# Direct on-chip hand-over of the first group's softmax shift rows from the bound-shift phase to attention, with the semaphores and load order around it

A Trainium2 kernel in raw Bass, reviewed for correctness before it was run.

## The reference

~~~python
import numpy as np
import jax
import jax.numpy as jnp
def _softmax(x, axis=-1):
    return jax.nn.softmax(x, axis=axis)
def _gelu(x):
    return jax.nn.gelu(x, approximate=True)
def _silu(x):
    return jax.nn.silu(x)
def _sigmoid(x):
    return jax.nn.sigmoid(x)
def _layernorm(x, axis=-1, eps=1e-05):
    m = jnp.mean(x, axis=axis, keepdims=True)
    v = jnp.var(x, axis=axis, keepdims=True)
    return (x - m) / jnp.sqrt(v + eps)
def _scatter_add(tgt, idx, src, axis=0):
    return tgt.at[idx].add(src)
def _segment_sum(src, seg, n):
    return jax.ops.segment_sum(src, seg, n)
kernel_name = 'mk_macaron_d1_jaxref_r8_f73259'
def setup_inputs(seed: int=0):
    np.random.seed(seed)
    _w = jnp.asarray
    def _L0_attn_setup():
        import jax, jax.numpy as jnp
        import numpy as np
        import math
        DIM = 128
        NUM_HEADS = 16
        HEAD_DIM = DIM // NUM_HEADS
        MAX_BIAS = 8.0
        SCALE = HEAD_DIM ** (-0.5)
        def _alibi_slopes(n):
            def pow2(n):
                start = 2.0 ** (-2.0 ** (-(math.log2(n) - 3)))
                return [start * start ** i for i in range(n)]
            if math.log2(n).is_integer():
                return pow2(n)
            c = 2 ** math.floor(math.log2(n))
            return pow2(c) + _alibi_slopes(2 * c)[0::2][:n - c]
        def _rotate_half(t):
            t1, t2 = jnp.split(t, 2, axis=-1)
            return jnp.concatenate([-t2, t1], axis=-1)
        key = jax.random.key(seed)
        k1, k2, k3, k4 = jax.random.split(key, 4)
        B, N, C = (2, 256, DIM)
        x = jax.random.normal(k1, (B, N, C), dtype=jnp.float32)
        qkv_w = jax.random.normal(k2, (3 * C, C), dtype=jnp.float32) * C ** (-0.5)
        proj_w = jax.random.normal(k3, (C, C), dtype=jnp.float32) * C ** (-0.5)
        proj_b = jax.random.normal(k4, (C,), dtype=jnp.float32) * 0.01
        slopes = jnp.asarray(np.array(_alibi_slopes(NUM_HEADS), dtype=np.float32))
        return {'x': x, 'qkv_w': qkv_w, 'proj_w': proj_w, 'proj_b': proj_b, 'slopes': slopes}
    _L0_attn_in = _L0_attn_setup()
    def _L0_ffn_setup():
        import jax, jax.numpy as jnp
        import numpy as np
        DIM = 128
        LATENT = 64
        INTER = 64
        SHARED = 512
        E = 8
        TOPK = 2
        NGROUP = 2
        TOPKG = 1
        NORM_TOPK = True
        SCALE = 1.0
        B, S = (2, 128)
        def relu2(x):
            r = jnp.maximum(x, 0.0)
            return r * r
        key = jax.random.key(seed)
        ks = jax.random.split(key, 8)
        def w(k, shape, std=0.02):
            return jax.random.normal(k, shape, dtype=jnp.float32) * std
        return {'x': jax.random.normal(ks[0], (B, S, DIM), dtype=jnp.float32), 'gate': w(ks[1], (E, DIM)), 'corr_bias': jnp.zeros((E,), jnp.float32), 'w1': w(ks[2], (E, INTER, LATENT)), 'w2': w(ks[3], (E, LATENT, INTER)), 'fc1_w': w(ks[4], (LATENT, DIM)), 'fc2_w': w(ks[5], (DIM, LATENT)), 'up_w': w(ks[6], (SHARED, DIM)), 'down_w': w(ks[7], (DIM, SHARED))}
    _L0_ffn_in = _L0_ffn_setup()
    _d = {'L0_attn_x': _L0_attn_in['x'], 'L0_attn_qkv_w': _L0_attn_in['qkv_w'], 'L0_attn_proj_w': _L0_attn_in['proj_w'], 'L0_attn_proj_b': _L0_attn_in['proj_b'], 'L0_attn_slopes': _L0_attn_in['slopes'], 'L0_ffn_gate': _L0_ffn_in['gate'], 'L0_ffn_corr_bias': _L0_ffn_in['corr_bias'], 'L0_ffn_w1': _L0_ffn_in['w1'], 'L0_ffn_w2': _L0_ffn_in['w2'], 'L0_ffn_fc1_w': _L0_ffn_in['fc1_w'], 'L0_ffn_fc2_w': _L0_ffn_in['fc2_w'], 'L0_ffn_up_w': _L0_ffn_in['up_w'], 'L0_ffn_down_w': _L0_ffn_in['down_w']}
    _x0 = _d['L0_attn_x']
    _d['L0_attn_x'] = jax.random.normal(jax.random.fold_in(jax.random.key(seed), 1), (4, 1024, 128), dtype=_x0.dtype)
    del _x0
    return _d
def reference(L0_attn_x, L0_attn_qkv_w, L0_attn_proj_w, L0_attn_proj_b, L0_attn_slopes, L0_ffn_gate, L0_ffn_corr_bias, L0_ffn_w1, L0_ffn_w2, L0_ffn_fc1_w, L0_ffn_fc2_w, L0_ffn_up_w, L0_ffn_down_w):
    def _L0_attn_ref(x, qkv_w, proj_w, proj_b, slopes):
        import jax, jax.numpy as jnp
        import numpy as np
        import math
        DIM = 128
        NUM_HEADS = 16
        HEAD_DIM = DIM // NUM_HEADS
        MAX_BIAS = 8.0
        SCALE = HEAD_DIM ** (-0.5)
        def _alibi_slopes(n):
            def pow2(n):
                start = 2.0 ** (-2.0 ** (-(math.log2(n) - 3)))
                return [start * start ** i for i in range(n)]
            if math.log2(n).is_integer():
                return pow2(n)
            c = 2 ** math.floor(math.log2(n))
            return pow2(c) + _alibi_slopes(2 * c)[0::2][:n - c]
        def _rotate_half(t):
            t1, t2 = jnp.split(t, 2, axis=-1)
            return jnp.concatenate([-t2, t1], axis=-1)
        B, N, C = x.shape
        H, D = (NUM_HEADS, HEAD_DIM)
        qkv = (x @ qkv_w.T).reshape(B, N, 3, H, D).transpose(2, 0, 3, 1, 4)
        q, k, v = (qkv[0], qkv[1], qkv[2])
        inv_freq = 1.0 / 10000.0 ** (jnp.arange(0, D, 2, dtype=jnp.float32) / D)
        freqs = jnp.arange(N, dtype=jnp.float32)[:, None] * inv_freq[None, :]
        sin = jnp.tile(jnp.sin(freqs), (1, 2))
        cos = jnp.tile(jnp.cos(freqs), (1, 2))
        q = q * cos + _rotate_half(q) * sin
        k = k * cos + _rotate_half(k) * sin
        attn = jnp.einsum('bhqd,bhkd->bhqk', q, k) * SCALE
        pos = jnp.arange(N, dtype=jnp.float32)
        diff = pos[None, :] - pos[:, None]
        diff = jnp.where(diff > 0, 0.0, diff)
        alibi = diff[None, :, :] * slopes[:, None, None] * MAX_BIAS
        attn = attn + alibi[None]
        w = jax.nn.softmax(attn, axis=-1)
        out = jnp.einsum('bhqk,bhkd->bhqd', w, v)
        out = out.transpose(0, 2, 1, 3).reshape(B, N, C)
        return out @ proj_w.T + proj_b
    def _L0_ffn_ref(x, gate, corr_bias, w1, w2, fc1_w, fc2_w, up_w, down_w):
        import jax, jax.numpy as jnp
        import numpy as np
        DIM = 128
        LATENT = 64
        INTER = 64
        SHARED = 512
        E = 8
        TOPK = 2
        NGROUP = 2
        TOPKG = 1
        NORM_TOPK = True
        SCALE = 1.0
        B, S = (2, 128)
        def relu2(x):
            r = jnp.maximum(x, 0.0)
            return r * r
        Bv, Sv, D = x.shape
        xf = x.reshape(-1, D)
        N = xf.shape[0]
        scores = jax.nn.sigmoid(xf.astype(jnp.float32) @ gate.T)
        sfc = scores + corr_bias
        gs = E // NGROUP
        if NGROUP > 1:
            group_scores = jax.lax.top_k(sfc.reshape(N, NGROUP, gs), 2)[0].sum(-1)
            gidx = jax.lax.top_k(group_scores, TOPKG)[1]
            gmask = jnp.zeros((N, NGROUP), sfc.dtype).at[jnp.arange(N)[:, None], gidx].set(1.0)
            smask = jnp.repeat(gmask, gs, axis=1)
            sfc = jnp.where(smask > 0, sfc, 0.0)
        sel = jax.lax.top_k(sfc, TOPK)[1]
        top_scores = jnp.take_along_axis(scores, sel, axis=1)
        if NORM_TOPK:
            top_scores = top_scores / (top_scores.sum(-1, keepdims=True) + 1e-20)
        flat = sel.reshape(-1)
        perm = jnp.argsort(flat, stable=True)
        sorted_eid = flat[perm]
        scores_sorted = top_scores.reshape(-1)[perm]
        tok = perm // TOPK
        lat = xf @ fc1_w.T
        xs = lat[tok]
        out = jnp.zeros_like(xs)
        for e in range(E):
            he = relu2(xs @ w1[e].T) @ w2[e].T
            out = jnp.where((sorted_eid == e)[:, None], he, out)
        out = out * scores_sorted[:, None]
        comb = jnp.zeros((N, LATENT), out.dtype).at[tok].add(out)
        routed = comb @ fc2_w.T * SCALE
        shared = relu2(xf @ up_w.T) @ down_w.T
        return (routed + shared).reshape(Bv, Sv, D)
    x = L0_attn_x
    x = x + 0.5 * _L0_ffn_ref(_layernorm(x, axis=-1), L0_ffn_gate, L0_ffn_corr_bias, L0_ffn_w1, L0_ffn_w2, L0_ffn_fc1_w, L0_ffn_fc2_w, L0_ffn_up_w, L0_ffn_down_w)
    x = x + _L0_attn_ref(_layernorm(x, axis=-1), L0_attn_qkv_w, L0_attn_proj_w, L0_attn_proj_b, L0_attn_slopes)
    x = x + 0.5 * _L0_ffn_ref(_layernorm(x, axis=-1), L0_ffn_gate, L0_ffn_corr_bias, L0_ffn_w1, L0_ffn_w2, L0_ffn_fc1_w, L0_ffn_fc2_w, L0_ffn_up_w, L0_ffn_down_w)
    return x
_drawn_inputs = setup_inputs
def setup_inputs(seed=0):
    import zlib
    import numpy as np
    out = dict(_drawn_inputs(seed))
    spreads = {'L0_ffn_corr_bias': (0.0, 0.8)}
    factors = {'L0_attn_proj_b': 5.595,
     'L0_ffn_gate': 8.0,
     'L0_ffn_w1': 8.0,
     'L0_ffn_w2': 8.0,
     'L0_ffn_fc1_w': 8.0,
     'L0_ffn_fc2_w': 8.0,
     'L0_ffn_down_w': 3.131}
    for name, (base, spread) in spreads.items():
        noise = np.random.default_rng([zlib.crc32(name.encode()), seed]).standard_normal(out[name].shape)
        drawn = base * np.exp(spread * noise) if base else spread * noise
        out[name] = jnp.asarray(drawn.astype(out[name].dtype))
    for name, factor in factors.items():
        out[name] = (out[name] * factor).astype(out[name].dtype)
    return out
~~~

## The kernel before

This version passed the check below.

Parts that the change does not touch are left out, as marked.

~~~python
from contextlib import ExitStack
import numpy as np
import concourse.bass as bass
from concourse import mybir
F32 = mybir.dt.float32
F32R = mybir.dt.float32r
BF16 = mybir.dt.bfloat16
ALU = mybir.AluOpType
ACT = mybir.ActivationFunctionType
AX = mybir.AxisListType
P = 128
BATCH, SEQ, DIM = 4, 1024, 128
HEADS = 16
HD = DIM // HEADS
HALF = HD // 2
EXPERTS, LATENT, INTER, SHARED = 8, 64, 64, 512
GROUPS = 2
PER_GROUP = EXPERTS // GROUPS
HIDDEN = SHARED + EXPERTS * INTER
HT = HIDDEN // P
ST = SHARED // P
CHUNK = 512
TILES = CHUNK // P
CHUNKS = BATCH * SEQ // CHUNK
HALVES = SEQ // CHUNK
GH = 4
HG = HEADS // GH
NGRP = BATCH * HG
KT = SEQ // P
PARTS = 3
VW = HD + 1
EPS = 1e-5
SCALE = HD ** -0.5
QK_ROWS = PARTS * PARTS * HD
SHIFT_ROW = QK_ROWS
PLAIN_K = SHIFT_ROW + PARTS
BIAS_ROW = 96
BIAS_ROWS = PARTS + KT * PARTS + PARTS
FULL_K = BIAS_ROW + BIAS_ROWS
SHIFT_LIMIT = 32.0
SLOTS = 3
PSTEPS = 4
FILL_FROM = 8
UNITS = KT * GH
ROUTE_STEPS = 15
QKV_COL = P
ROT_COL = QKV_COL + 3 * DIM
IN_COL = ROT_COL + 2 * DIM
W_COLS = IN_COL + HIDDEN
class Chunk:
    def __init__(self, pair, k):
# ... lines 52 to 54 left out
        self.half = k % 2
        self.seen = self.batch + 1
        self.loads_ahead = not (isinstance(self.n, int) and self.n + 2 >= CHUNKS)
        self.at_least = self.n if isinstance(pair, int) else 2 + k
    def next(self, by=1):
        return Chunk(self.pair, self.k + by)
# ... lines 61 to 70 left out
def shape_constants():
# ... lines 72 to 78 left out
    block, r = pos // P, pos % P
    part = np.arange(BIAS_ROWS) % PARTS
    kside, qside = np.zeros((BIAS_ROWS, SEQ)), np.zeros((BIAS_ROWS, SEQ))
    kside[:PARTS], qside[:PARTS] = r, 1.0
    for j in range(KT):
        at = PARTS * (1 + j)
        kside[at:at + PARTS] = P * (block - j)
        qside[at:at + PARTS] = block == j
    kside[-PARTS:], qside[-PARTS:] = 1.0, -r
    c["biasrows"] = np.stack([qside, kside], 1).astype(np.float32)
    sel = np.zeros((BIAS_ROWS, 2, 4), np.float32)
    for row in range(BIAS_ROWS):
        last = row >= BIAS_ROWS - PARTS
        sel[row, 0, 3 if last else part[row]] = 1.0
        sel[row, 1, part[row] if last else 3] = 1.0
    c["biassel"] = sel.reshape(BIAS_ROWS, 8)
    key, query = np.arange(P)[:, None], np.arange(P)[None, :]
# ... lines 96 to 101 left out
def program(nc, io, consts, out):
    ctx = ExitStack()
    with ctx:
        def sb(name, shape, dt=F32):
            return ctx.enter_context(nc.sbuf_tensor(name, shape, dt))
        def sem(name):
            return ctx.enter_context(nc.semaphore(name))
        x1_dram = nc.dram_tensor("x1_scratch", [BATCH * SEQ, DIM], F32)
        part_dram = [nc.dram_tensor(f"{n}_parts", [PARTS, BATCH * DIM, SEQ], BF16) for n in "qk"]
        shift_dram = nc.dram_tensor("shift_parts", [PARTS, BATCH * HEADS, SEQ], BF16)
        v_dram = nc.dram_tensor("v_scratch", [NGRP, P, KT, GH * VW], F32)
        o_dram = nc.dram_tensor("o_scratch", [BATCH * HEADS, VW, SEQ], F32)
        x_tiles = io["L0_attn_x"].rearrange("b (h t p) c -> (b h) p t c", p=P, t=TILES)
        x1_tiles = x1_dram[:, :].rearrange("(n t p) c -> n p t c", p=P, t=TILES)
        out_tiles = out.rearrange("b (h t p) c -> (b h) p t c", p=P, t=TILES)
        part_chunk = [d[:, :].rearrange("a (b c) (h t) -> b h c a t", b=BATCH, h=HALVES) for d in part_dram]
        part_group = [d[:, :].rearrange("a (g j d) t -> g a d j t", j=GH, d=HD) for d in part_dram]
        shift_group = shift_dram[:, :, :].rearrange("a (g j) t -> g a j t", j=GH)
        shift_heads = shift_dram[:, :, :].rearrange("a (b h) t -> a h b t", b=BATCH)
        shift_rows = shift_dram[:, :, :].rearrange("a (g j) (q r) -> g (j q) a r", j=GH, r=P)
        v_chunk = v_dram[:, :, :, :].rearrange("(b g) p (h k) c -> b h p g (k c)", b=BATCH, h=HALVES)
        v_group = v_dram[:, :, :, :]
        o_group = o_dram[:, :, :].rearrange("(g j) r t -> g j r t", j=GH)
        rden_dram = nc.dram_tensor("rden_scratch", [BATCH * HEADS, SEQ], F32)
        den_batch = o_dram[:, :, :].rearrange("(b j) r (e t) -> b j e r t", b=BATCH, t=P)[:, :, :, HD, :]
        rden_batch = rden_dram[:, :].rearrange("(b j) (e t) -> b j e t", b=BATCH, t=P)
        rden_chunk = rden_dram[:, :].rearrange("(b j) (h t) -> b h j t", b=BATCH, h=HALVES)
        o_chunk = o_dram[:, :, :].rearrange("(b j) r (h t) -> b h j r t", b=BATCH, h=HALVES)
        ident = sb("ident", [P, P])
        earlier = sb("earlier", [P, EXPERTS, EXPERTS])
        corr = sb("corr", [P, EXPERTS])
        proj_bias = sb("proj_bias", [P, DIM])
        w_hi = sb("w_hi", [P, W_COLS], F32R)
        w_lo = sb("w_lo", [P, W_COLS], F32R)
        w_out = sb("w_out", [P, HT, DIM])
        proj_t = sb("proj_t", [P, DIM])
        headsum = sb("headsum", [P, HEADS], BF16)
        norm_max = sb("norm_max", [HEADS, 2, CHUNKS])
        bound_ok = sb("bound_ok", [1, 1], mybir.dt.int32)
        head_scale = sb("head_scale", [P, BATCH * HEADS, 3])
        diag = sb("diag", [P, 2, P])
        bias_rows = sb("bias_rows", [P, 2, SEQ], BF16)
        bias_sel = sb("bias_sel", [P, 8])
        x_ln = sb("x_ln", [P, 2, TILES, DIM])
        rope = sb("rope", [P, 4, SEQ])
        q_op = [sb(f"q_op{i}", [P, GH, SEQ], BF16) for i in range(2)]
        k_op = [sb(f"k_op{i}", [P, GH, SEQ], BF16) for i in range(2)]
        ones = sb("ones", [HEADS, SEQ], BF16)
        x_in = sb("x_in", [P, 2, TILES, DIM])
        o_in = sb("o_in", [P, 2, CHUNK])
        rden = sb("rden", [P, 2, CHUNK])
        den_all = sb("den_all", [P, BATCH, P])
        den_rec = sb("den_rec", [P, BATCH, P])
        ln_loaded, rope_loaded = [sem("ln_loaded0"), sem("ln_loaded1")], sem("rope_loaded")
        qk_loaded = [sem("qk_loaded0"), sem("qk_loaded1")]
        in_loaded = [sem("in_loaded0"), sem("in_loaded1")]
        den_loaded, den_turned, den_stored = sem("den_loaded"), sem("den_turned"), sem("den_stored")
        shift_stored = sem("shift_stored")
        w_ready = sem("w_ready")
        f_loaded, c_loaded, t_loaded = sem("f_loaded"), sem("c_loaded"), sem("t_loaded")
        with nc.Block() as block, ExitStack() as own:
            def tmp(name, shape, dt=F32):
                return own.enter_context(nc.sbuf_tensor(name, shape, dt))
            raw_up = tmp("raw_up", [P, ST, DIM])
            raw_w1 = tmp("raw_w1", [P, 4, LATENT])
            raw_w2 = tmp("raw_w2", [LATENT, EXPERTS, INTER])
            raw_fc1 = tmp("raw_fc1", [LATENT, DIM])
            raw_fc2 = tmp("raw_fc2", [P, LATENT])
            raw_down = tmp("raw_down", [P, SHARED])
            raw_gate = tmp("raw_gate", [EXPERTS, DIM])
            raw_qkv = tmp("raw_qkv", [P, 3, DIM])
            raw_proj = tmp("raw_proj", [P, DIM])
            w_all = tmp("w_all", [P, W_COLS])
            w1_t = tmp("w1_t", [LATENT, EXPERTS * INTER])
            fc2_t = tmp("fc2_t", [LATENT, DIM])
            headsum_f32 = tmp("headsum_f32", [P, HEADS])
            bias_f32 = tmp("bias_f32", [P, 2, SEQ])
            slope8 = tmp("slope8", [P, BATCH * HEADS])
            part_hi = tmp("part_hi", [P, BATCH * HEADS], BF16)
            part_mid = tmp("part_mid", [P, BATCH * HEADS], BF16)
            part_low = tmp("part_low", [P, BATCH * HEADS], BF16)
            rest1 = tmp("rest1", [P, BATCH * HEADS])
            rest2 = tmp("rest2", [P, BATCH * HEADS])
            bank = [own.enter_context(nc.psum_tensor(f"prep{i}", [P, CHUNK], F32)) for i in range(8)]
            prep_mm, prep_cp, prep_v = sem("prep_mm"), sem("prep_cp"), sem("prep_v")
            shared_in, w_whole, hi_ready = sem("shared_in"), sem("w_whole"), sem("hi_ready")
            known = IN_COL + SHARED
            gate_cols, qkv_cols, rot_cols = w_all[:, 0:P], w_all[:, QKV_COL:ROT_COL], w_all[:, ROT_COL:IN_COL]
            slopes = io["L0_attn_slopes"].rearrange("(a h) -> a h", a=1)
            br = slice(BIAS_ROW, FULL_K)
            fold_loads = [
                (ident[:, :], consts["ident"]),
                (raw_w1[:, :, :], io["L0_ffn_w1"].rearrange("(t e) i l -> (e i) t l", e=2)),
                (raw_w2[:, :, :], io["L0_ffn_w2"].rearrange("e l i -> l e i")),
                (raw_fc1[:, :], io["L0_ffn_fc1_w"]),
                (raw_fc2[:, :], io["L0_ffn_fc2_w"]),
            ]
            loads = [
                (raw_up[:, :, :], io["L0_ffn_up_w"].rearrange("(t p) c -> p t c", p=P)),
                (raw_down[:, :], io["L0_ffn_down_w"]),
                (raw_gate[:, :], io["L0_ffn_gate"]),
                (raw_qkv[:, :, :], io["L0_attn_qkv_w"].rearrange("(s p) c -> p s c", p=P)),
                (raw_proj[:, :], io["L0_attn_proj_w"]),
# ... lines 205 to 227 left out
            def _(pool):
                for i in range(2):
                    nc.gpsimd.memset(q_op[i][64:BIAS_ROW], 0.0)
                    nc.gpsimd.memset(k_op[i][64:BIAS_ROW], 1.0)
                nc.gpsimd.memset(ones[:, :], 1.0)
# ... lines 233 to 269 left out
            def _(dve):
# ... lines 271 to 319 left out
                v.tensor_tensor(w_lo[:, known:W_COLS], w_all[:, known:W_COLS], w_hi[:, known:W_COLS],
                                ALU.subtract).then_inc(w_ready, 1)
        token_pass(nc, sem, 1, locals())
        bound_shift(nc, sem, locals())
        exact_maxima(nc, sem, locals())
        attention(nc, sem, locals())
        token_pass(nc, sem, 2, locals())
def token_pass(nc, sem, number, env):
    first = number == 1
# ... lines 329 to 332 left out
    RT = HT - ST
    with ExitStack() as own:
        def sb(name, shape, dt=F32):
            return own.enter_context(nc.sbuf_tensor(f"p{number}_{name}", shape, dt))
        def ps(name, shape):
            return own.enter_context(nc.psum_tensor(f"p{number}_{name}", shape, F32))
        def s(name):
            return sem(f"p{number}_{name}")
        x = sb("x", [P, 2, TILES, DIM])
        stats = sb("stats", [P, 2, TILES, 6])
# ... lines 343 to 388 left out
        if first:
# ... lines 390 to 396 left out
            squares = sb("squares", [P, 2, CHUNK], BF16)
            parts = sb("parts", [P, 2, PARTS, CHUNK], BF16)
            v_ext = sb("v_ext", [P, HG, TILES, GH * VW])
            ones_set, xt2_high = s("ones_set"), s("xt2_high")
# ... lines 401 to 405 left out
            parts_ready, parts_stored = [s("q_parts"), s("k_parts")], [s("q_stored"), s("k_stored")]
        else:
            x_in, o_in, rden, in_loaded = env["x_in"], env["o_in"], env["rden"], env["in_loaded"]
            x_biased = sb("x_biased", [P, TILES, DIM])
# ... lines 410 to 414 left out
        def _(sp):
            def load(c):
                if first:
                    sp.dma_start(x_ln[:, c.half], env["x_tiles"][c.n]).then_inc(ln_loaded[c.half], 16)
                else:
                    load_merge(sp, env, c)
            def load_residual(c):
# ... lines 422 to 431 left out
            def lead():
                if first:
                    load_residual(Chunk(0, 0))
                    load_residual(Chunk(0, 1))
                else:
                    load_sums(sp, env, BATCH - 1)
                    store_reciprocals(sp, env, BATCH - 1)
                    sp.wait_ge(env["den_stored"], 16 * BATCH)
            def body(c, end):
                if not end and c.loads_ahead:
                    sp.wait_ge(norm_ready if first else merged, c.n + 1)
                    load(c.next(2))
                if first and c.at_least >= 1:
                    store_qkv(c.next(-1))
                sp.wait_ge(res_ready, c.n + 1)
                sp.dma_start((env["x1_tiles"] if first else env["out_tiles"])[c.n], res[:, :, :]
                             ).then_inc(res_stored, 16)
                if first and not end and c.loads_ahead:
# ... lines 450 to 459 left out
        def _(pe):
# ... lines 461 to 506 left out
            def outputs(c, tiles):
                if tiles[0] == 0 and c.at_least >= 1:
                    pe.wait_ge(res_ready, c.n)
                for t in tiles:
                    for m in range(HT):
                        if t == 0:
                            if m < ST:
                                pe.wait_ge(sq_pool, ST * c.n + m + 1)
                            else:
                                pe.wait_ge(scaled_ready, RT * c.n + m - ST + 1)
                        last = nc.tensor.matmul(ps_o[:, t, :], hid[:, m, t * P:(t + 1) * P], w_out[:, m, :],
# ... lines 518 to 558 left out
            def body(c, end):
# ... lines 560 to 575 left out
                if first and c.at_least >= 1:
                    turn2(c.next(-1), c.n + (1 if end else 2))
                if not end:
                    turn_gate(c.next())
# ... lines 580 to 591 left out
        def _(act):
# ... lines 593 to 618 left out
            def relus(c, m):
                act.wait_ge(hid_made, HT * c.n + m + 1)
                if c.at_least >= 1:
                    if m < ST:
                        act.wait_ge(sq_pool, ST * (c.n - 1) + m + 1)
                    else:
                        act.wait_ge(sq_act, RT * (c.n - 1) + m - ST + 1)
                nc.scalar.activation(relu[:, m, :], ps_h[:, m % 2, :], ACT.Relu).then_inc(relu_ready, 1)
# ... lines 627 to 638 left out
            def take_v(c):
                act.wait_ge(v_made, c.n + 1)
                if c.at_least >= 1:
                    act.wait_ge(v_stored, 16 * HG * c.n)
                else:
                    act.wait_ge(ones_set, 1)
                v_ps = ps_q[:, 0, :].rearrange("p (t g j c) -> p g t j c", t=TILES, g=HG, c=HD)
# ... lines 646 to 679 left out
            def tail(c):
                if first:
                    fill_bias_rows(on_scalar(nc), env, env["head_scale"], (env["q_op"][0], env["k_op"][0]))
                    take_xt2(c)
                    take_v(c)
# ... lines 685 to 742 left out
        def _(dve):
# ... lines 744 to 768 left out
            def normalise_o(c):
                dve.wait_ge(in_loaded[c.half], 48 * c.seen)
                if c.at_least >= 1:
                    dve.wait_ge(proj_made, c.n)
# ... lines 773 to 796 left out
            def norm_source(c):
                return x_ln[:, c.half] if first else x[:, c.half]
            def norm_moments(c):
                if first:
                    dve.wait_ge(ln_loaded[c.half], 16 * c.seen)
                moments(norm_source(c), 0, norm_step, c.n)
            def norm_centre(c):
# ... lines 804 to 877 left out
            def residual(c):
                dve.wait_ge(ffn_made, c.n + 1)
                if first:
                    dve.wait_ge(x_loaded[c.half], 16 * c.seen)
                if c.at_least >= 1:
                    dve.wait_ge(res_stored, 16 * c.n)
# ... lines 884 to 917 left out
            def lead():
# ... lines 919 to 927 left out
                if first:
                    norm_centre(Chunk(0, 1))
                else:
                    normalise_o(Chunk(0, 1))
                    reciprocals(nc, dve, env, BATCH - 1)
# ... lines 933 to 984 left out
def store_reciprocals(sp, env, batch):
    sp.wait_ge(env["den_turned"], batch + 1)
    sp.dma_start(env["rden_batch"][batch], env["den_rec"][:, batch]).then_inc(env["den_stored"], 16)
def load_parts(sp, env, group, q_op, k_op, loaded):
    for a in range(PARTS):
        for b in range(PARTS):
            at = HD * (PARTS * a + b)
            sp.dma_start(q_op[at:at + HD], env["part_group"][0][group, b]).then_inc(loaded, 16)
            sp.dma_start(k_op[at:at + HD], env["part_group"][1][group, a]).then_inc(loaded, 16)
PART_LOADS = 2 * PARTS * PARTS
# ... lines 995 to 1009 left out
def bound_shift(nc, sem, env):
    norm_max, bound_ok, ident = env["norm_max"], env["bound_ok"], env["ident"]
    ones = env["ones"]
    with ExitStack() as own:
        def sb(name, shape, dt=F32):
            return own.enter_context(nc.sbuf_tensor(f"bs_{name}", shape, dt))
# ... lines 1016 to 1023 left out
        hi, mid = sb("hi", [HEADS, BATCH], BF16), sb("mid", [HEADS, BATCH], BF16)
        part = sb("part", [HEADS, PARTS, BATCH])
        shift = sb("shift", [HEADS, PARTS, BATCH, SEQ], BF16)
        ps = own.enter_context(nc.psum_tensor("bs_ps", [P, CHUNK], F32))
        step, rooted, turned = sem("bs_step"), sem("bs_rooted"), sem("bs_turned")
        half_set, ready, judged = sem("bs_half_set"), sem("bs_ready"), sem("bs_judged")
        rows = [(a, b) for a in range(PARTS) for b in range(BATCH)]
        def widen(multiply, a, b):
            return multiply(shift[:, a, b, :], ones[:, :], part[:, a, b:b + 1])
        block = own.enter_context(nc.Block())
        @block.gpsimd
# ... lines 1035 to 1037 left out
            pool.wait_ge(step, 2)
            nc.gpsimd.tensor_tensor(bound[:, :], product[:, :], half[:, :], ALU.pow).then_inc(rooted, 1)
        @block.tensor
        def _(pe):
            pe.wait_ge(judged, 1)
            nc.tensor.transpose(ps[0:1, 0:HEADS], all_within[:, :], ident[0:HEADS, 0:HEADS]).then_inc(turned, 1)
        @block.vector
        def _(dve):
            v = nc.vector
            v.tensor_reduce(both[:, :, :], norm_max[:, :, :].rearrange("h s (b c) -> h s b c", c=HALVES),
                            AX.X, ALU.max).then_inc(step, 1)
            dve.wait_ge(step, 1)
            v.tensor_tensor(product[:, :], both[:, 0, :], both[:, 1, :], ALU.mult).then_inc(step, 1)
            dve.wait_ge(rooted, 1)
            v.tensor_scalar(within[:, :], bound[:, :], SHIFT_LIMIT, None, ALU.is_le).then_inc(step, 1)
            dve.wait_ge(step, 3)
            v.tensor_reduce(all_within[:, :], within[:, :], AX.X, ALU.min).then_inc(judged, 1)
            v.tensor_scalar(minus[:, :], bound[:, :], -1.0, None, ALU.mult).then_inc(step, 1)
            dve.wait_ge(step, 4)
            v.tensor_copy(hi[:, :], minus[:, :]).then_inc(step, 1)
            dve.wait_ge(step, 5)
            v.tensor_copy(part[:, 0, :], hi[:, :])
            v.tensor_tensor(left[:, :], minus[:, :], hi[:, :], ALU.subtract).then_inc(step, 1)
            dve.wait_ge(step, 6)
            v.tensor_copy(mid[:, :], left[:, :]).then_inc(step, 1)
            dve.wait_ge(step, 7)
            v.tensor_copy(part[:, 1, :], mid[:, :])
            v.tensor_tensor(part[:, 2, :], left[:, :], mid[:, :], ALU.subtract).then_inc(step, 1)
            dve.wait_ge(step, 8)
            for a, b in rows[3:]:
                last = widen(on_vector(nc), a, b)
            last.then_inc(ready, 1)
            dve.wait_ge(turned, 1)
            v.tensor_reduce(bound_ok[:, :], ps[0:1, 0:HEADS], AX.X, ALU.min).then_inc(step, 1)
        @block.scalar
        def _(act):
            act.wait_ge(step, 8)
            for a, b in rows[:3]:
                last = widen(on_scalar(nc), a, b)
            last.then_inc(ready, 1)
        @block.sync
        def _(sp):
            load_parts(sp, env, 0, env["q_op"][0], env["k_op"][0], env["qk_loaded"][0])
            sp.wait_ge(ready, 2)
            for a in range(PARTS):
                sp.dma_start(env["shift_heads"][a], shift[:, a]).then_inc(env["shift_stored"], 16)
def exact_maxima(nc, sem, env):
    ident, diag, head_scale, bound_ok = env["ident"], env["diag"], env["head_scale"], env["bound_ok"]
    with ExitStack() as own:
        def sb(name, shape, dt=F32):
            return own.enter_context(nc.sbuf_tensor(f"mx_{name}", shape, dt))
        def s(name):
            return sem(f"mx_{name}")
        q_op, k_op = env["q_op"][1], env["k_op"][1]
        now = sb("now", [P, 2, GH, 3])
        largest = sb("largest", [P, UNITS])
        largest_t = sb("largest_t", [UNITS, P])
        rest = sb("rest", [UNITS, P])
        shift = sb("shift", [UNITS, PARTS, P], BF16)
        scores = own.enter_context(nc.psum_tensor("mx_scores", [P, 2, SEQ], F32))
        ps_t = own.enter_context(nc.psum_tensor("mx_ps_t", [P, CHUNK], F32))
        loaded, now_set, bias_set = s("loaded"), s("now_set"), s("bias_set")
        scores_made, diag_added, reduced = s("scores_made"), s("diag_added"), s("reduced")
        turned, part_step, shift_ready, shift_stored = s("turned"), s("part_step"), s("shift_ready"), s("shift_stored")
        block = own.enter_context(nc.Block())
        @block.sync
        def _(sp):
            with sp.If(sp.value_load(bound_ok[0:1, 0:1], min_val=0, max_val=1) == 0):
                sp.wait_ge(env["shift_stored"], 16 * PARTS)
                load_parts(sp, env, 0, q_op, k_op, loaded)
                with sp.Fori(0, NGRP - 1) as g:
                    sp.wait_ge(scores_made, UNITS * (g + 1))
                    load_parts(sp, env, g + 1, q_op, k_op, loaded)
                    sp.wait_ge(shift_ready, g + 1)
                    sp.dma_start(env["shift_rows"][g], shift[:, :, :]).then_inc(shift_stored, 16)
                sp.wait_ge(shift_ready, NGRP)
                sp.dma_start(env["shift_rows"][NGRP - 1], shift[:, :, :]).then_inc(shift_stored, 16)
                sp.wait_ge(shift_stored, 16 * NGRP)
        @block.tensor
        def _(pe):
            with pe.If(pe.value_load(bound_ok[0:1, 0:1], min_val=0, max_val=1) == 0):
                with pe.Fori(0, NGRP) as g:
                    pe.wait_ge(loaded, 16 * PART_LOADS * (g + 1))
                    pe.wait_ge(bias_set, g + 1)
                    for j in range(GH):
                        for qt in range(KT):
                            u = KT * j + qt
                            pe.wait_ge(reduced, UNITS * g + u + 1)
                            for lo, hi, behind in pieces(qt * P):
                                rows = FULL_K if behind else PLAIN_K
                                last = nc.tensor.matmul(scores[:, u % 2, lo:hi], q_op[0:rows, j, qt * P:(qt + 1) * P],
                                                        k_op[0:rows, j, lo:hi], start=True, stop=True)
                            last.then_inc(scores_made, 1)
                    pe.wait_ge(reduced, UNITS * (g + 1) + 2)
                    nc.tensor.transpose(ps_t[0:UNITS, 0:P], largest[:, :], ident[:, :]).then_inc(turned, 1)
        @block.vector
        def _(dve):
            with dve.If(dve.value_load(bound_ok[0:1, 0:1], min_val=0, max_val=1) == 0):
                v = nc.vector
                v.memset(largest[:, :], 0.0).then_inc(reduced, 2)
                def fill(g, par):
                    v.tensor_copy(now[:, par], head_scale[:, bass.ds(GH * g, GH), :]).then_inc(now_set, 1)
                    dve.wait_ge(now_set, g + 1)
                    fill_bias_rows(on_vector(nc), env, now[:, par], (q_op, k_op)).then_inc(bias_set, 1)
                def group(g, par, end):
                    for j in range(GH):
                        for qt in range(KT):
                            u = KT * j + qt
                            dve.wait_ge(scores_made, UNITS * g + u + 1)
                            block_at = scores[:, u % 2, qt * P:(qt + 1) * P]
                            v.scalar_tensor_tensor(out=block_at, in0=diag[:, 1, :],
                                                   scalar=now[:, par, j, 0:1], in1=block_at,
                                                   op0=ALU.mult, op1=ALU.add).then_inc(diag_added, 1)
                            dve.wait_ge(diag_added, UNITS * g + u + 1)
                            v.tensor_reduce(largest[:, u:u + 1], scores[:, u % 2, :], AX.X, ALU.max).then_inc(reduced, 1)
                    if not end:
                        fill(g + 1, 1 - par)
                    dve.wait_ge(turned, g + 1)
                    v.tensor_scalar(largest_t[:, :], ps_t[0:UNITS, 0:P], -1.0, None, ALU.mult).then_inc(part_step, 1)
                    dve.wait_ge(part_step, 4 * g + 1)
                    if not isinstance(g, int) or g >= 1:
                        dve.wait_ge(shift_stored, 16 * g)
                    v.tensor_copy(shift[:, 0, :], largest_t[:, :]).then_inc(part_step, 1)
                    dve.wait_ge(part_step, 4 * g + 2)
                    v.tensor_tensor(rest[:, :], largest_t[:, :], shift[:, 0, :], ALU.subtract).then_inc(part_step, 1)
                    dve.wait_ge(part_step, 4 * g + 3)
                    v.tensor_copy(shift[:, 1, :], rest[:, :]).then_inc(part_step, 1)
                    dve.wait_ge(part_step, 4 * g + 4)
                    v.tensor_tensor(shift[:, 2, :], rest[:, :], shift[:, 1, :], ALU.subtract).then_inc(shift_ready, 1)
                fill(0, 0)
                group(0, 0, False)
                with dve.Fori(0, NGRP // 2 - 1) as pair:
                    group(2 * pair + 1, 1, False)
                    group(2 * pair + 2, 0, False)
                group(NGRP - 1, 1, True)
def attention(nc, sem, env):
    diag, head_scale = env["diag"], env["head_scale"]
    with ExitStack() as own:
        def sb(name, shape, dt=F32):
            return own.enter_context(nc.sbuf_tensor(f"at_{name}", shape, dt))
        def s(name):
            return sem(f"at_{name}")
        q_op, k_op = env["q_op"], env["k_op"]
        now = sb("now", [P, 2, GH, 3])
        v_op = [sb(f"v_op{i}", [P, KT, GH * VW]) for i in range(2)]
        weights = sb("weights", [P, PSTEPS, GH, SEQ])
        o_out = sb("o_out", [P, SEQ])
        start = sb("start", [1, 3])
        scores = own.enter_context(nc.psum_tensor("at_scores", [P, SLOTS, SEQ], F32))
        acc = own.enter_context(nc.psum_tensor("at_acc", [P, SEQ], F32))
        qk_loaded, v_loaded = env["qk_loaded"], [s("v_loaded0"), s("v_loaded1")]
        now_set, bias_set = s("now_set"), s("bias_set")
        scores_made, diag_added = s("scores_made"), s("diag_added")
        slots_free = s("slots_free")
        steps_free = s("steps_free")
        o_ready, o_stored = s("o_ready"), s("o_stored")
        block = own.enter_context(nc.Block())
        def in_groups(eng, body):
            body(0, 0, 0, False)
            with eng.Fori(0, NGRP // 2 - 1) as pair:
                body(2 * pair + 1, 1, pair, False)
                body(2 * pair + 2, 0, pair + 1, False)
            body(NGRP - 1, 1, NGRP // 2 - 1, True)
        @block.sync
        def _(sp):
            def load_shift(g, par):
                sp.dma_start(q_op[par][SHIFT_ROW:PLAIN_K], env["shift_group"][g]).then_inc(qk_loaded[par], 16)
            def load(g, par):
                load_parts(sp, env, g, q_op[par], k_op[par], qk_loaded[par])
                load_shift(g, par)
            def load_v(g, par):
                sp.dma_start(v_op[par][:, :, :], env["v_group"][g]).then_inc(v_loaded[par], 16)
            def store(g):
                sp.wait_ge(o_ready, 2 * g + 4)
                for j in range(GH):
                    sp.dma_start(env["o_group"][g, j], o_out[32 * j:32 * j + VW, :]).then_inc(o_stored, 16)
            sp.wait_ge(env["shift_stored"], 16 * PARTS)
            load_shift(0, 0)
            load_v(0, 0)
            load(1, 1)
            load_v(1, 1)
            with sp.Fori(0, NGRP // 2 - 1) as pair:
                for par in range(2):
                    g = 2 * pair + par
                    sp.wait_ge(scores_made, UNITS * (g + 1))
                    load(g + 2, par)
                    sp.wait_ge(steps_free, KT * (g + 1) + PSTEPS)
                    load_v(g + 2, par)
                    store(g)
            for b in range(BATCH - 1):
                load_sums(sp, env, b)
            store(NGRP - 2)
            for b in range(BATCH - 1):
                store_reciprocals(sp, env, b)
            sp.wait_ge(env["den_stored"], 16 * (BATCH - 1))
            load_merge(sp, env, Chunk(0, 0))
            load_merge(sp, env, Chunk(0, 1))
            store(NGRP - 1)
            sp.wait_ge(o_stored, 16 * GH * NGRP + 1)
        @block.gpsimd
        def _(pool):
            nc.gpsimd.memset(start[:, 0:1], 0.0).then_inc(slots_free, SLOTS)
            nc.gpsimd.memset(start[:, 1:2], 0.0).then_inc(steps_free, PSTEPS)
            nc.gpsimd.memset(start[:, 2:3], 0.0).then_inc(o_stored, 1)
        @block.tensor
        def _(pe):
            def score(g, par, seen, u):
                kt, j = divmod(u, GH)
                if u == 0:
                    pe.wait_ge(qk_loaded[par], 16 * (PART_LOADS + 1) * (seen + 1))
                    if not (isinstance(g, int) and g == 0):
                        pe.wait_ge(bias_set, g)
                before = {0: 2, 1: 3, 2: 1}.get(u, u + 1)
                pe.wait_ge(slots_free, UNITS * g + before)
                for lo, hi, ahead in pieces((kt + 1) * P):
                    rows = PLAIN_K if ahead else FULL_K
                    last = nc.tensor.matmul(scores[:, u % SLOTS, lo:hi], k_op[par][0:rows, j, kt * P:(kt + 1) * P],
                                            q_op[par][0:rows, j, lo:hi], start=True, stop=True)
                last.then_inc(scores_made, 1)
            def weigh(g, par, seen, kt, half):
                if half == 0:
                    pe.wait_ge(slots_free, SLOTS + UNITS * g + GH * (kt + 1))
                    if kt == 0:
                        pe.wait_ge(v_loaded[par], 16 * (seen + 1))
                if kt == 0:
                    pe.wait_ge(o_ready, 2 * g + 1 + half)
                cols = slice(half * CHUNK, (half + 1) * CHUNK)
                for j in range(GH):
                    last = nc.tensor.matmul(acc[32 * j:32 * j + VW, cols], v_op[par][:, kt, VW * j:VW * (j + 1)],
                                            weights[:, kt % PSTEPS, j, cols], start=(kt == 0), stop=(kt == KT - 1))
                if half == 1:
                    last.then_inc(steps_free, 1)
            def body(g, par, seen, end):
                def ahead(kt, j):
                    if kt < KT:
                        score(g, par, seen, GH * kt + j)
                    elif not end:
                        score(g + 1, 1 - par, seen + par, GH * (kt - KT) + j)
                for kt in range(KT):
                    ahead(kt + 1, 2)
                    weigh(g, par, seen, kt, 0)
                    ahead(kt + 1, 3)
                    ahead(kt + 2, 0)
                    weigh(g, par, seen, kt, 1)
                    ahead(kt + 2, 1)
            for u in range(GH + 2):
                score(0, 0, 0, u)
            in_groups(pe, body)
        @block.vector
        def _(dve):
            v = nc.vector
            def take_scales(g, par):
                v.tensor_copy(now[:, par], head_scale[:, bass.ds(GH * g, GH), :]).then_inc(now_set, 1)
            def read_acc(g, half):
                if half == 0:
# ... lines 1293 to 1295 left out
                v.tensor_copy(o_out[:, cols], acc[:, cols]).then_inc(o_ready, 1)
            def body(g, par, seen, end):
                for u in range(UNITS):
                    kt, j = divmod(u, GH)
                    if u in (GH + 1, GH + 2) and (not isinstance(g, int) or g > 0):
                        read_acc(g - 1, u - GH - 1)
                    dve.wait_ge(scores_made, UNITS * g + u + 1)
# ... lines 1303 to 1310 left out
                    if u >= FILL_FROM and u % 2 == 0 and n < 2 * GH and not end:
                        if n == 0:
                            dve.wait_ge(now_set, g + 2)
                        row = fill_bias_row(on_vector(nc), env, now[:, 1 - par], (q_op[1 - par], k_op[1 - par]), n)
                        if n == 2 * GH - 1:
                            row.then_inc(bias_set, 1)
            v.memset(acc[:, :], 0.0).then_inc(o_ready, 2)
            take_scales(0, 0)
# ... lines 1319 to 1332 left out
_INS = ["L0_attn_x", "L0_attn_qkv_w", "L0_attn_proj_w", "L0_attn_proj_b", "L0_attn_slopes", "L0_ffn_gate",
        "L0_ffn_corr_bias", "L0_ffn_w1", "L0_ffn_w2", "L0_ffn_fc1_w", "L0_ffn_fc2_w", "L0_ffn_up_w",
        "L0_ffn_down_w"]
def kernel(**inputs):
# ... lines 1337 to 1340 left out
    for name in _INS:
        a = np.ascontiguousarray(inputs[name])
        arrays[f"in_{name}_dram"] = a
        io[name] = nc.dram_tensor(f"in_{name}_dram", a.shape, mybir.dt.from_np(a.dtype), kind="ExternalInput").ap()
    for name, a in shape_constants().items():
        arrays[f"const_{name}"] = a
        consts[name] = nc.dram_tensor(f"const_{name}", a.shape, mybir.dt.from_np(a.dtype), kind="ExternalInput").ap()
    out = nc.dram_tensor("out_0_dram", (BATCH, SEQ, DIM), F32, kind="ExternalOutput").ap()
# ... lines 1349 to 1352 left out
~~~

## The change

Attention's first group used to get its three shift rows by a DRAM round trip: store the shift parts, wait for the stores, then load them into `q_op[0]`. The new version copies group 0's rows straight from the SBUF `shift` tensor into `q_op[0]`, counted by `first_shift`, so the first scores no longer wait for the stores. The exact-maxima branch overwrites those rows from DRAM when it has replaced the shifts. `load_v(0, 0)` moves ahead of the `shift_stored` wait, and the `qk_loaded` thresholds are adjusted for the missing load.

~~~diff
--- before.py
+++ after.py
@@ -155,9 +155,9 @@
         ln_loaded, rope_loaded = [sem("ln_loaded0"), sem("ln_loaded1")], sem("rope_loaded")
         qk_loaded = [sem("qk_loaded0"), sem("qk_loaded1")]
         in_loaded = [sem("in_loaded0"), sem("in_loaded1")]
         den_loaded, den_turned, den_stored = sem("den_loaded"), sem("den_turned"), sem("den_stored")
-        shift_stored = sem("shift_stored")
+        shift_stored, first_shift = sem("shift_stored"), sem("first_shift")
         w_ready = sem("w_ready")
         f_loaded, c_loaded, t_loaded = sem("f_loaded"), sem("c_loaded"), sem("t_loaded")
         with nc.Block() as block, ExitStack() as own:
             def tmp(name, shape, dt=F32):
@@ -1079,8 +1079,11 @@
         def _(sp):
             load_parts(sp, env, 0, env["q_op"][0], env["k_op"][0], env["qk_loaded"][0])
             sp.wait_ge(ready, 2)
             for a in range(PARTS):
+                row = env["q_op"][0][SHIFT_ROW + a:SHIFT_ROW + a + 1]
+                sp.dma_start(row, shift[0:GH, a, 0, :]).then_inc(env["first_shift"], 16)
+            for a in range(PARTS):
                 sp.dma_start(env["shift_heads"][a], shift[:, a]).then_inc(env["shift_stored"], 16)
 def exact_maxima(nc, sem, env):
     ident, diag, head_scale, bound_ok = env["ident"], env["diag"], env["head_scale"], env["bound_ok"]
     with ExitStack() as own:
@@ -1098,8 +1101,9 @@
         ps_t = own.enter_context(nc.psum_tensor("mx_ps_t", [P, CHUNK], F32))
         loaded, now_set, bias_set = s("loaded"), s("now_set"), s("bias_set")
         scores_made, diag_added, reduced = s("scores_made"), s("diag_added"), s("reduced")
         turned, part_step, shift_ready, shift_stored = s("turned"), s("part_step"), s("shift_ready"), s("shift_stored")
+        replaced = s("replaced")
         block = own.enter_context(nc.Block())
         @block.sync
         def _(sp):
             with sp.If(sp.value_load(bound_ok[0:1, 0:1], min_val=0, max_val=1) == 0):
@@ -1112,8 +1116,11 @@
                     sp.dma_start(env["shift_rows"][g], shift[:, :, :]).then_inc(shift_stored, 16)
                 sp.wait_ge(shift_ready, NGRP)
                 sp.dma_start(env["shift_rows"][NGRP - 1], shift[:, :, :]).then_inc(shift_stored, 16)
                 sp.wait_ge(shift_stored, 16 * NGRP)
+                sp.wait_ge(env["first_shift"], 16 * PARTS)
+                sp.dma_start(env["q_op"][0][SHIFT_ROW:PLAIN_K], env["shift_group"][0]).then_inc(replaced, 16)
+                sp.wait_ge(replaced, 16)
         @block.tensor
         def _(pe):
             with pe.If(pe.value_load(bound_ok[0:1, 0:1], min_val=0, max_val=1) == 0):
                 with pe.Fori(0, NGRP) as g:
@@ -1199,22 +1206,19 @@
                 body(2 * pair + 2, 0, pair + 1, False)
             body(NGRP - 1, 1, NGRP // 2 - 1, True)
         @block.sync
         def _(sp):
-            def load_shift(g, par):
-                sp.dma_start(q_op[par][SHIFT_ROW:PLAIN_K], env["shift_group"][g]).then_inc(qk_loaded[par], 16)
             def load(g, par):
                 load_parts(sp, env, g, q_op[par], k_op[par], qk_loaded[par])
-                load_shift(g, par)
+                sp.dma_start(q_op[par][SHIFT_ROW:PLAIN_K], env["shift_group"][g]).then_inc(qk_loaded[par], 16)
             def load_v(g, par):
                 sp.dma_start(v_op[par][:, :, :], env["v_group"][g]).then_inc(v_loaded[par], 16)
             def store(g):
                 sp.wait_ge(o_ready, 2 * g + 4)
                 for j in range(GH):
                     sp.dma_start(env["o_group"][g, j], o_out[32 * j:32 * j + VW, :]).then_inc(o_stored, 16)
+            load_v(0, 0)
             sp.wait_ge(env["shift_stored"], 16 * PARTS)
-            load_shift(0, 0)
-            load_v(0, 0)
             load(1, 1)
             load_v(1, 1)
             with sp.Fori(0, NGRP // 2 - 1) as pair:
                 for par in range(2):
@@ -1243,9 +1247,13 @@
         def _(pe):
             def score(g, par, seen, u):
                 kt, j = divmod(u, GH)
                 if u == 0:
-                    pe.wait_ge(qk_loaded[par], 16 * (PART_LOADS + 1) * (seen + 1))
+                    if isinstance(g, int) and g == 0:
+                        pe.wait_ge(qk_loaded[0], 16 * PART_LOADS)
+                        pe.wait_ge(env["first_shift"], 16 * PARTS)
+                    else:
+                        pe.wait_ge(qk_loaded[par], 16 * ((PART_LOADS + 1) * (seen + 1) - (1 - par)))
                     if not (isinstance(g, int) and g == 0):
                         pe.wait_ge(bias_set, g)
                 before = {0: 2, 1: 3, 2: 1}.get(u, u + 1)
                 pe.wait_ge(slots_free, UNITS * g + before)
~~~

## The check

The check is the build for the chip, then a run in the instruction-level simulator with its race detector on. The run must end, and the outputs must be finite and agree with the reference within bounds. The ways it can end:

A. it passes
B. a data race: two accesses to the same memory (SBUF, PSUM or DRAM) that nothing orders, a PSUM bank conflict among them
C. a semaphore race: a wait that different increments can meet, or an increment or clear that is not ordered with a wait and can change what the wait sees
D. deadlock or hang: instructions wait on each other for ever, whether the build finds the cycle, the simulator stops, or the run times out
E. NaN or inf turns up in an output or on the way
F. wrong values: finite, but they differ from the reference by more than the check allows
G. a read of memory that was never written or still holds another tile's data, or an access out of bounds
H. the build refuses the kernel: no space, an operand or instruction that the hardware rules do not allow, or a check of the builder such as low-precision accumulation
I. the chip stops the program with an error

## The review, before the run

**Indices and shapes: safe.** Group 0 is batch 0, heads 0 to 3, and `shift[0:GH, a, 0, :]` is exactly that. The destination `q_op[0][SHIFT_ROW + a:SHIFT_ROW + a + 1]` is [1, 4, 1024] against [4, 1024]. The element order agrees. The passing version already has a DMA with unequal shapes: `rden_batch[batch]` is [16, 8, 128] and `den_rec[:, batch]` is [128, 128].

**Rows 72 to 74 of `q_op[0]`: safe.** The earlier memset is in the setup block. `load_parts` writes rows 0 to 71 and the bias rows begin at 96. PE waits for `first_shift` 48, which is all three copies.

**Semaphore counts: safe.**
- `qk_loaded[0]` gets 18·16 = 288 for group 0, then 19·16 per later even group. For g=2, `seen`=1 and the wait is 16·(38−1) = 592 = 288+304.
- Odd groups wait 16·19·(seen+1), as before.
- `load(2, 0)` is issued only after group 0's 32 scores, so it cannot satisfy the first wait early.

**Exact-maxima branch: safe.** SP waits for `first_shift`, overwrites the rows from DRAM after `shift_stored` reaches 16·NGRP, then waits for `replaced`. The block's end separates this from attention.

**Source production: safe.** `sp.wait_ge(ready, 2)` covers both engines that widen rows.

**Lifetime of `bs_shift`: least trusted.** `shift` is [16, 3, 4, 1024] bf16, 24 KiB per partition on partitions 0 to 15. It belongs to `bound_shift`'s `ExitStack` and is freed when that function returns. Its DMAs into `shift_heads` are still in flight then, because nothing in that block waits for `shift_stored`. The kernel gives no sign that a block's end drains DMAs: attention ends with an explicit `sp.wait_ge(o_stored, ...)`, and attention itself waits for `shift_stored`.

Attention allocates from the same base. `now` takes 96 B and the two `v_op` tensors take 1152 B each. `weights`, 64 KiB, therefore starts about 2.4 KB in. The visible bound-shift tensors ahead of `shift` are tiny, so `shift` starts a few hundred bytes in and reaches to about 25 KB. It overlaps `weights` steps 0 and 1 and very probably `v_op[0]`.

Before the change, two things protected these bytes:
- SP waited for `shift_stored` before `load_v(0, 0)`.
- PE's first score needed `load_shift(0, 0)`, issued after that wait. Every exponential written to `weights` was therefore behind the stores too.

The change removes both:
- `load_v(0, 0)` now precedes `sp.wait_ge(env["shift_stored"], 16 * PARTS)`. It may overwrite bytes that the `first_shift` and `shift_heads` copies still read. Sharing the SP queue is no remedy: the Trainium skill's page "DMA: Bandwidth & Descriptors" says the same engine or queue does not order two DMAs, and the completion semaphore does.
- The first score waits for `qk_loaded[0]` at 288 and `first_shift` at 48, not for `shift_stored`. The `shift_heads` stores are issued after the `first_shift` copies and counted elsewhere. The first group's writes to `weights` follow scores that need no `shift_stored`. `steps_free` begins with PSTEPS from the pool engine and gives no ordering either.

SP's later `shift_stored` wait gates only `load(1, 1)` and what follows. PE meets that at group 1, after group 0's early `weights` writes. `exact_maxima` waits for `shift_stored` only inside its `If`. With layer-normed inputs and eight-wide heads the bound should stay under 32, so that branch is probably skipped.

This is an unordered read and write of the same SBUF bytes. If the store loses on hardware, later heads' shift parts in DRAM are corrupted. In the simulator the race detector should report it first.

**Numerics: safe.** The same bf16 parts arrive by another route.

Chances: A 11%, B 80%, C 2%, D 1%, E 1%, F 2%, G 1%, H 2%, I 0%.

Forecast: B

## The result

The version failed with a data race.

~~~text
RaceCondition: Single-core race (core 0)
WRITE(at_v_op0) without proper synchronization with prior op READ(bs_shift) that updates first_shift to 16, but this WRITE only waited on first_shift >= 0. Both are SDMA packets (numbered per (queue, engine) ring, over the whole run, in the order their producers registered them): prior is packets on HWDGE queue of SP (qSPDynamicHW) engines 0,1,2,3 (#109 on engine 0); current is packets on HWDGE queue of SP (qSPDynamicHW) engines 0,1,2,3,4,5,6,7,8,9,10,11,12,13,14,15 (#115 on engine 0): the two DMAs spray these bytes over their engines differently (or the simulator does not know which engine mo [cut]
Prior Instruction I-3027 :  SP DMACopy wait:S[bs_ready]>=2 out=[dt.bfloat16@q_op0_set+294912:[[4096, 1], [1024, 4], [1, 1024]]] in=[dt.bfloat16@bs_shift_set:[[12288, 4], [1, 1], [1, 1024]]] queue=qSPDynamicHW mode=Copy oob_is_err=True cce_op=AluOpType.bypass single_packet=False ant_dge_precooked=False  update:S[first_shift]+=16
Current Instruction I-4173 :  SP DMACopy out=[dt.float32@at_v_op0_set:[[288, 128], [1, 288]]] in=[dt.float32@v_scratch_set:[[288, 128], [1, 288]]] queue=qSPDynamicHW mode=Copy oob_is_err=True cce_op=AluOpType.bypass single_packet=False ant_dge_precooked=True  update:S[at_v_loaded0]+=16
~~~

## The repair

A later version passed the same check. Against the failing version:

~~~diff
--- before.py
+++ after.py
@@ -141,23 +141,22 @@
         head_scale = sb("head_scale", [P, BATCH * HEADS, 3])
         diag = sb("diag", [P, 2, P])
         bias_rows = sb("bias_rows", [P, 2, SEQ], BF16)
         bias_sel = sb("bias_sel", [P, 8])
         x_ln = sb("x_ln", [P, 2, TILES, DIM])
         rope = sb("rope", [P, 4, SEQ])
         q_op = [sb(f"q_op{i}", [P, GH, SEQ], BF16) for i in range(2)]
         k_op = [sb(f"k_op{i}", [P, GH, SEQ], BF16) for i in range(2)]
         ones = sb("ones", [HEADS, SEQ], BF16)
-        x_in = sb("x_in", [P, 2, TILES, DIM])
-        o_in = sb("o_in", [P, 2, CHUNK])
-        rden = sb("rden", [P, 2, CHUNK])
-        den_all = sb("den_all", [P, BATCH, P])
-        den_rec = sb("den_rec", [P, BATCH, P])
+        bound_rows = sb("bound_rows", [HEADS, PARTS, BATCH, SEQ], BF16)
+        x_in = x_ln
+        o_in, rden = (rope[:, i, :].rearrange("p (h t) -> p h t", h=HALVES) for i in range(2))
+        den_all, den_rec = (rope[:, 2 + i, 0:BATCH * P].rearrange("p (b t) -> p b t", b=BATCH) for i in range(2))
         ln_loaded, rope_loaded = [sem("ln_loaded0"), sem("ln_loaded1")], sem("rope_loaded")
         qk_loaded = [sem("qk_loaded0"), sem("qk_loaded1")]
         in_loaded = [sem("in_loaded0"), sem("in_loaded1")]
         den_loaded, den_turned, den_stored = sem("den_loaded"), sem("den_turned"), sem("den_stored")
         shift_stored, first_shift = sem("shift_stored"), sem("first_shift")
         w_ready = sem("w_ready")
         f_loaded, c_loaded, t_loaded = sem("f_loaded"), sem("c_loaded"), sem("t_loaded")
         with nc.Block() as block, ExitStack() as own:
             def tmp(name, shape, dt=F32):
@@ -1017,19 +1016,19 @@
         both = sb("both", [HEADS, 2, BATCH])
         bound = sb("bound", [HEADS, BATCH])
         half = sb("half", [HEADS, BATCH])
         within = sb("within", [HEADS, BATCH])
         all_within = sb("all_within", [HEADS, 1])
         minus = sb("minus", [HEADS, BATCH])
         left = sb("left", [HEADS, BATCH])
         hi, mid = sb("hi", [HEADS, BATCH], BF16), sb("mid", [HEADS, BATCH], BF16)
         part = sb("part", [HEADS, PARTS, BATCH])
-        shift = sb("shift", [HEADS, PARTS, BATCH, SEQ], BF16)
+        shift = env["bound_rows"]
         ps = own.enter_context(nc.psum_tensor("bs_ps", [P, CHUNK], F32))
         step, rooted, turned = sem("bs_step"), sem("bs_rooted"), sem("bs_turned")
         half_set, ready, judged = sem("bs_half_set"), sem("bs_ready"), sem("bs_judged")
         rows = [(a, b) for a in range(PARTS) for b in range(BATCH)]
         def widen(multiply, a, b):
             return multiply(shift[:, a, b, :], ones[:, :], part[:, a, b:b + 1])
         block = own.enter_context(nc.Block())
         @block.gpsimd
         def _(pool):
~~~

## Which parts matter

Each of these was run through the same check:

- only the part of the repair at lines 150 to 154 (from `x_in = sb("x_in", [P, 2, TILES, DIM])`) of the failing version: failed with a data race, as before

## Why

**The fault.** `bound_shift` declares `shift = sb("shift", [HEADS, PARTS, BATCH, SEQ], BF16)` in its own `ExitStack`. Its bytes are free for later tensors as soon as the function returns. The change adds three DMAs that read them, `sp.dma_start(row, shift[0:GH, a, 0, :]).then_inc(env["first_shift"], 16)`, and no wait in that block covers their completion. Attention then allocates over the same space. The message names `at_v_op0` and `bs_shift`, so the two share bytes.

**Order of events on SP:**
1. After `sp.wait_ge(ready, 2)`, SP issues the three `first_shift` copies and the three `shift_heads` stores.
2. In `exact_maxima`, SP would wait for `first_shift` only inside the `If`. The reported `first_shift >= 0` fits a branch not taken.
3. Attention's first SP instruction is now `load_v(0, 0)`. It stands before `sp.wait_ge(env["shift_stored"], 16 * PARTS)`, and the printed instruction carries no wait.

The prior instruction is the copy for `a` = 0: its output offset 294912 is 72 · 4096 elements, row `SHIFT_ROW`, and it raises `first_shift` to 16. The `v_op[0]` load may write while this copy still reads. Both DMAs are on SP's queue, but the copy runs on engines 0 to 3 and the load on engines 0 to 15. The tool says that the two spray these bytes differently over their engines, or that the simulator does not know the engine (its text is cut there), so queue order does not settle which comes first.

Before the change, `shift` was read only by the `shift_heads` stores, and SP waited for all of them before `load_v(0, 0)`.

**The repair.** Two lines act together. `bound_rows = sb("bound_rows", [HEADS, PARTS, BATCH, SEQ], BF16)` declares the tensor in `program`'s context, and `shift = env["bound_rows"]` makes the bound-shift phase use it. No later tensor can receive those bytes while the DMAs read them. This is a cure: the shared memory is gone, and the early `load_v(0, 0)` stays.

Lines 150 to 154 alone still failed with a data race. That block contains the `bound_rows` declaration, so declaring it while `shift` stays local does not help. The `shift` line depends on the declaration and cannot stand alone.

The new `x_in`, `o_in`, `rden`, `den_all` and `den_rec` reuse `x_ln` and `rope`. By the code they touch neither `bs_shift` nor `at_v_op0`. They give back 16 KiB per partition (4 + 4 + 4 + 2 + 2), against 24 KiB that `bound_rows` holds throughout. Making room is the likely purpose; whether the build needs it was not run.

**Not settled.** The tool's message shows one pair. By the printed code, group 0's scores no longer depend on `shift_stored`, so early writes to `weights` could also meet the `shift_heads` stores. That, and the effect of only moving `load_v(0, 0)` back behind its wait, were not run. Such a move would leave SP waiting for `shift_stored` but not for `first_shift`.

## On a chip

It could do harm on a chip: `v` data landing before the copy has read its source would put wrong values into a shift row of `q_op[0]`. This rests on the Trainium skill's page "DMA: Bandwidth & Descriptors", which says that nothing orders DMAs across the 16 engines and that the completion semaphore is the ordering available. No hardware run is shown, so how often it would happen is unknown.

## The review in hindsight

The forecast was right, and so was the place. The deciding step was to ask who owns the source bytes after `bound_shift` returns: "It belongs to `bound_shift`'s `ExitStack` and is freed when that function returns." The review then laid attention's tensors from the same base and saw that `load_v(0, 0)` had moved ahead of the wait. The reported pair is the one it names in "bytes that the `first_shift` and `shift_heads` copies still read".

One step reached the right conclusion, but its reason can be made more exact. "Sharing the SP queue is no remedy" rests on a rule whose stated hazard is a DMA reading what an earlier one wrote. Here a later DMA writes what an earlier one reads, and the same page says that on one engine's queue a later completion does guarantee that the earlier read has finished. What defeats that here is the engine split: a four-row source against a 128-partition destination, which the tool gives as engines 0 to 3 against 0 to 15. The two access shapes show this before any run.

The review also stresses the `shift_heads` stores against `weights`. No run shown confirms that second race.

## What to carry to other kernels

When a change adds an asynchronous read of a scoped buffer, find where the buffer's scope ends and what waits for that read's completion before the next owner of the bytes writes them. When a load is moved ahead of a wait, list every buffer that the wait protected, including tensors that only share an address with its destination. Do not count on two DMAs from one issuing engine being ordered: compare how each spreads over the DMA engines, and check for a wait on the earlier one's full completion count or for memory that is not shared.
